# A change to a kernel

A Trainium2 kernel in Tile for eight cores. Each change is traced through the code before it is run; then its result is given, and at the end why.

## The inputs

From the reference program:

~~~python
kernel_name = 'mk_perceiver_d1_seqx_r4_394631'
~~~

The reference program's inputs, by name, type and shape, before any split over the cores:

~~~text
x: bfloat16 [128, 32, 256]
ctx_768: bfloat16 [128, 257, 192]
L0_xattn_Wq: bfloat16 [256, 512]
L0_xattn_Wk: bfloat16 [192, 512]
L0_xattn_Wv: bfloat16 [192, 512]
L0_xattn_Wo: bfloat16 [512, 256]
L0_xattn_bo: bfloat16 [256]
L0_attn_ln_g: bfloat16 [256]
L0_attn_ln_b: bfloat16 [256]
L0_attn_Wx: bfloat16 [256, 256]
L0_attn_Ww: bfloat16 [256, 256]
L0_attn_bw: bfloat16 [256]
L0_attn_Wk: bfloat16 [256, 256]
L0_attn_Wv: bfloat16 [256, 256]
L0_attn_Wr: bfloat16 [256, 256]
L0_attn_Wo: bfloat16 [256, 256]
L0_ffn_U1: bfloat16 [256, 64]
L0_ffn_V1: bfloat16 [64, 1024]
L0_ffn_b1: bfloat16 [1024]
L0_ffn_U2: bfloat16 [1024, 64]
L0_ffn_V2: bfloat16 [64, 256]
L0_ffn_b2: bfloat16 [256]
~~~

## The kernel

This version passes the check below.

~~~python
import numpy as np
import ml_dtypes
import concourse.bass as bass
from concourse import mybir
from concourse.libnrt import PhysicalAddress, get_dma_mask_from_physical, logical_to_physical_core_id
BF = mybir.dt.bfloat16
F32 = mybir.dt.float32
U32 = mybir.dt.uint32
AF = mybir.ActivationFunctionType
OP = mybir.AluOpType
EPS = 1e-5
LIM = 40.0
def input_shard_spec():
    s = ("core_a", "core_b", "hbm")
    return {"x": (s, None, None), "ctx_768": (s, None, None)}
def _consts():
    ident = np.eye(128)
    mr = np.zeros((128, 256))
    mk = np.zeros((128, 256))
    sel = np.zeros((128, 256))
    for b in range(4):
        o = 32 * b
        for i in range(16):
            t = 16 + i
            c = b * 16 + i
            mr[o + 16:o + t + 1, c] = -1
            sel[o + t, c] = -1
            mk[o + i + 1:o + 16, c] = -1
        for k in range(2):
            m = 8 + 16 * k
            for i in range(8):
                c = 64 + b * 16 + k * 8 + i
                mr[o + m:o + m + i + 1, c] = -1
                sel[o + m + i, c] = -1
                s = m - 8 + i
                mk[o + s + 1:o + m, c] = -1
        for t in range(32):
            m = (t // 8) * 8 + 4
            c = 128 + b * 32 + t
            sel[o + t, c] = -1
            if t >= m:
                mr[o + m:o + t + 1, c] = -1
                mk[o + m:o + t + 1, c] = 1
            else:
                mr[o + t + 1:o + m, c] = 1
                mk[o + t + 1:o + m, c] = -1
    big = np.concatenate([mr, mk, sel], axis=1)
    selz = np.zeros((128, 8, 64))
    maskl = np.zeros((128, 4, 32))
    maskv = np.zeros((128, 8))
    for h in range(8):
        selz[64, h] = 1
        for b in range(4):
            selz[96 + h * 4 + b, h] = 1
            maskl[96 + h * 4 + b, b] = 1
            for g in range(4):
                maskv[g * 32 + h * 4 + b, h] = 1
    maskk = np.zeros((128, 4, 8, 4))
    for t in range(4):
        for half in range(2):
            maskk[64 * half:64 * half + 64, t, 2 * t + half, :] = 1
    e0 = np.zeros((128, 128))
    e0[0] = 1
    allc = np.concatenate([ident, big, selz.reshape(128, 512), maskl.reshape(128, 128), maskv,
                           maskk.reshape(128, 128), e0], axis=1).astype(ml_dtypes.bfloat16)
    dm = np.zeros((128, 2, 32), np.float32)
    for b in range(4):
        for s in range(32):
            for t in range(s, (s // 8) * 8 + 8):
                dm[32 * b + s, :, t] = 1
    ind = np.zeros((128, 4, 2, 128))
    es = np.zeros((128, 4, 32))
    for p in range(128):
        h4, si = p // 32, p % 32
        es[p, :, si] = 1
        for b in range(4):
            for hh in range(2):
                ind[p, b, hh, 96 + (4 * hh + h4) * 4 + b] = 1
    safe = np.concatenate([ind.reshape(128, 1024), es.reshape(128, 128)], axis=1).astype(ml_dtypes.bfloat16)
    return allc, dm.reshape(128, 64), safe
def kernel(tc, ins, outs):
    nc = tc.nc
    out = outs[0]
    allc_np, dm_np, safe_np = _consts()
    allc_d = nc.inline_tensor(allc_np, name="allc_tbl")
    dm_d = nc.inline_tensor(dm_np, name="dm_tbl")
    safe_d = nc.inline_tensor(safe_np, name="safe_tbl")
    NCC = allc_np.shape[1]
    with tc.sbuf_pool(name="w", bufs=1) as wp, tc.sbuf_pool(name="a", bufs=2) as ap, \
            tc.psum_pool(name="ps", bufs=1) as pp:
        V, S, G, T = nc.vector, nc.scalar, nc.gpsimd, nc.tensor
        def W(shape, dt, name):
            return wp.tile(shape, dt, name=name)
        def MM(shape, dt, name, tag="ma"):
            return pp.tile(shape, dt, name=name, tag=tag, bufs=2)
        S.preload_act_table_set("natural_log_exp_and_others")
        x_sb = W([128, 4, 256], BF, "x_sb")
        xd = ins["x"][:, :, :].flatten_outer_dims().rearrange("(g p) d -> p g d", p=128)
        ident = W([128, 128], BF, "ident")
        wk = W([128, 2, 512], BF, "wk")
        wq = W([128, 2, 512], BF, "wq")
        nc.sync.dma_start(out=x_sb[:, 0], in_=xd[:, 0])
        nc.scalar.dma_start(out=ident[:], in_=allc_d[:, 0:128])
        nc.sync.dma_start(out=wq[:], in_=ins["L0_xattn_Wq"][:, :].rearrange("(k p) c -> p k c", p=128))
        nc.scalar.dma_start(out=wk[:, 0, :], in_=ins["L0_xattn_Wk"][0:128, :])
        nc.scalar.dma_start(out=wk[0:64, 1, :], in_=ins["L0_xattn_Wk"][128:192, :])
        ctx = W([128, 16, 2, 256], BF, "ctx")
        cd = ins["ctx_768"]
        q2 = W([128, 16, 8, 32], BF, "q2")
        cl = W([16, 256], BF, "cl")
        V.memset(cl[:, 192:256], 0.0)
        V.memset(wk[64:128, 1, :], 0.0)
        V.memset(ctx[:, 0:4, :, 192:256], 1.0)
        V.memset(q2[64:128, 0:4], 0.0)
        for b0 in range(4, 16, 4):
            G.memset(ctx[:, b0:b0 + 4, :, 192:256], 1.0)
        def load_ctx(g):
            n = 2 if g == 0 else 4
            for b in range(4 * g, 4 * g + 4, n):
                for j in range(2):
                    nc.sync.dma_start(out=ctx[:, b:b + n, j, 0:192],
                                      in_=cd[b:b + n, j:256:2, :].rearrange("b p d -> p b d"))
        load_ctx(0)
        nc.sync.dma_start(out=x_sb[:, 1:4], in_=xd[:, 1:4])
        nc.scalar.dma_start(out=cl[:, 0:192], in_=cd[:, 256, :])
        tb = W([128, 904], BF, "tb")
        nc.sync.dma_start(out=tb[:], in_=allc_d[:, 896:1800])
        klbd = W([128, 4, 4, 128], BF, "klbd")
        G.memset(klbd[:, :, :, 0:96], 0.0)
        wv1 = W([128, 512], BF, "wv1")
        nc.sync.dma_start(out=wv1[:], in_=ins["L0_xattn_Wv"][0:128, :])
        wv2 = W([128, 512], BF, "wv2")
        w2x = W([128, 4, 512], BF, "w2x")
        G.memset(wv2[64:128], 0.0)
        G.memset(w2x[64:96], 0.0)
        nc.sync.dma_start(out=wv2[0:64, :], in_=ins["L0_xattn_Wv"][128:192, :])
        nc.sync.dma_start(out=w2x[0:64], in_=ins["L0_xattn_Wv"][128:192, :].unsqueeze(1).to_broadcast([64, 4, 512]))
        wo = W([128, 4, 256], BF, "wo")
        nc.sync.dma_start(out=wo[:], in_=ins["L0_xattn_Wo"][:, :].rearrange("(t p) d -> p t d", p=128))
        bo = W([128, 256], BF, "bo")
        nc.sync.dma_start(out=bo[:], in_=ins["L0_xattn_bo"][:].partition_broadcast(128))
        load_ctx(1)
        ws = {}
        def load_ws(n):
            ws[n] = W([128, 2, 256], BF, "a" + n)
            nc.sync.dma_start(out=ws[n][:], in_=ins["L0_attn_" + n][:, :].rearrange("(k p) c -> p k c", p=128))
        for n in ("Wx", "Ww", "Wr"):
            load_ws(n)
        lng = W([128, 2], BF, "lng")
        lnb = W([128, 2], BF, "lnb")
        nc.sync.dma_start(out=lng[:], in_=ins["L0_attn_ln_g"][:].rearrange("(k p) -> p k", p=128))
        nc.sync.dma_start(out=lnb[:], in_=ins["L0_attn_ln_b"][:].rearrange("(k p) -> p k", p=128))
        bw = W([128, 256], BF, "bw")
        G.memset(bw[:], 0.0)
        nc.sync.dma_start(out=bw[0:1, :], in_=ins["L0_attn_bw"][:].unsqueeze(0))
        mm_ = W([128, 768], BF, "mm_")
        load_ws("Wk")
        load_ws("Wv")
        nc.sync.dma_start(out=mm_[:], in_=allc_d[:, 128:896])
        G.memset(q2[64:128, 4:16], 0.0)
        dm = W([128, 64], F32, "dm")
        nc.sync.dma_start(out=dm[:], in_=dm_d[:, :])
        load_ws("Wo")
        load_ctx(2)
        load_ctx(3)
        u1 = W([128, 2, 128], BF, "u1")
        v1 = W([65, 1024], BF, "v1")
        u2 = W([128, 8, 128], BF, "u2")
        v2 = W([65, 256], BF, "v2")
        PT = W([65, 4, 128], BF, "PT")
        QT = W([65, 4, 128], BF, "QT")
        def load_ffn():
            G.memset(u1[:], 0.0)
            G.memset(u2[:], 0.0)
            G.memset(PT[64:65], 1.0)
            G.memset(QT[64:65], 1.0)
            nc.gpsimd.dma_start(out=u1[:, :, 0:64], in_=ins["L0_ffn_U1"][:, :].rearrange("(k p) c -> p k c", p=128))
            nc.gpsimd.dma_start(out=v1[0:64, :], in_=ins["L0_ffn_V1"][:, :])
            nc.gpsimd.dma_start(out=v1[64:65, :], in_=ins["L0_ffn_b1"][:].unsqueeze(0))
            nc.gpsimd.dma_start(out=u2[:, :, 0:64], in_=ins["L0_ffn_U2"][:, :].rearrange("(k p) c -> p k c", p=128))
            nc.gpsimd.dma_start(out=v2[0:64, :], in_=ins["L0_ffn_V2"][:, :])
            nc.gpsimd.dma_start(out=v2[64:65, :], in_=ins["L0_ffn_b2"][:].unsqueeze(0))
        mrk = mm_[:, 0:512]
        msel = mm_[:, 512:768]
        selz = tb[:, 0:512].rearrange("p (h c) -> p h c", h=8)
        maskl = tb[:, 512:640]
        maskv = tb[:, 640:648]
        maskk = tb[:, 648:776].rearrange("p (t h b) -> p t h b", t=4, h=8)
        e0 = tb[:, 776:904]
        NB = 2
        K16 = [W([128, 2, 4, 32], BF, "K16_%d" % i) for i in range(NB)]
        K80 = [W([128, 2, 4, 32], BF, "K80_%d" % i) for i in range(NB)]
        K81 = [W([128, 2, 4, 32], BF, "K81_%d" % i) for i in range(NB)]
        Ac = [W([128, 2, 2, 32], BF, "Ac_%d" % i) for i in range(NB)]
        Abd = [W([128, 2, 2, 4, 32], BF, "Abd_%d" % i) for i in range(NB)]
        def rec_zero():
          for i in range(NB):
            for z in (K16[i], K80[i], K81[i], Ac[i], Abd[i]):
                G.memset(z[:], 0.0)
        mhalf = W([128, 1], F32, "mhalf")
        G.memset(mhalf[:], -0.5)
        def layernorm(src, dst, pre, fold2=False, pool=False):
            st = ap.tile([128, 6], F32, name=pre + "st")
            V.bn_stats(out=st[:], in_=src)
            mv = ap.tile([128, 2], F32, name=pre + "mv")
            V.bn_aggr(out=mv[:], in_=st[:])
            rs = ap.tile([128, 1], F32, name=pre + "rs")
            if pool:
                ve = ap.tile([128, 1], F32, name=pre + "ve")
                V.tensor_scalar(ve[:], mv[:, 1:2], EPS, None, OP.add)
                G.tensor_tensor(rs[:], ve[:], mhalf[:], OP.pow)
            else:
                lv = ap.tile([128, 1], F32, name=pre + "lv")
                vv = ap.tile([128, 1], F32, name=pre + "vv")
                if fold2:
                    V.tensor_scalar(vv[:], mv[:, 1:2], 1.0 + EPS, EPS * EPS, OP.mult, OP.add)
                else:
                    V.tensor_scalar(vv[:], mv[:, 1:2], EPS, None, OP.add)
                S.activation(lv[:], vv[:], AF.Ln)
                S.activation(rs[:], lv[:], AF.Exp, scale=-0.5)
            V.tensor_scalar(dst, src, mv[:, 0:1], rs[:], OP.subtract, OP.mult)
        qT = W([128, 4, 512], BF, "qT")
        q1 = W([128, 16, 8, 32], BF, "q1")
        wkT = W([128, 4, 256], BF, "wkT")
        def queries(g):
            xn = ap.tile([128, 256], BF, name="xn")
            layernorm(x_sb[:, g, :], xn[:], "l1")
            xnT_ps = MM([128, 2, 128], BF, "xnT_ps")
            for k in range(2):
                T.transpose(xnT_ps[:, k, :], xn[:, k * 128:(k + 1) * 128], ident[:])
            xnT = ap.tile([128, 2, 128], BF, name="xnT")
            V.tensor_copy(xnT[:], xnT_ps[:])
            if g == 0:
                wkT_ps = MM([128, 4, 2, 128], BF, "wkT_ps", tag="st")
                for t in range(4):
                    for k in range(2):
                        T.transpose(wkT_ps[:, t, k, :], wk[:, k, t * 128:(t + 1) * 128], ident[:])
                S.copy(wkT[:], wkT_ps[:].rearrange("p t k c -> p t (k c)"))
            q_ps = MM([128, 4, 128], F32, "q_ps")
            for t in range(4):
                for k in range(2):
                    T.matmul(q_ps[:, t, :], wq[:, k, t * 128:(t + 1) * 128], xnT[:, k, :], start=(k == 0), stop=(k == 1))
            qs = qT[:, :, g * 128:(g + 1) * 128]
            S.copy(qs, q_ps[:])
            if g == 0:
                pre["ct"] = ct_pair(0)
            for k in range(2):
                p1 = [MM([128, 4, 128], F32, "qp%d" % half) for half in range(2)]
                for t in range(4):
                    for half in range(2):
                        r = slice(64 * half, 64 * half + 64)
                        T.matmul(p1[half][:, t, :], wkT[r, t, k * 128:(k + 1) * 128], qs[r, t, :], start=True, stop=True)
                for half in range(2):
                    n = 128 if k == 0 else 64
                    o = (q1 if k == 0 else q2)[0:n, 4 * g:4 * g + 4, half:8:2, :].rearrange("p b t s -> p t b s")
                    i_ = p1[half][0:n].rearrange("p t (b s) -> p t b s", b=4)
                    e_ = (V.tensor_copy if half == 0 else S.copy)(o, i_)
                    if half == 0:
                        anchors["dve"] = e_
            if g == 0:
                pre["p"] = scores(0, pre["ct"][:, 0])
        clT = W([128, 2, 16], BF, "clT")
        def leftover():
            clT_ps = MM([128, 2, 16], BF, "clT_ps", tag="mr")
            for k in range(2):
                T.transpose(clT_ps[:, k, :], cl[:, k * 128:(k + 1) * 128], ident[0:16, 0:16])
            V.tensor_copy(clT[:], clT_ps[:])
            clTx = W([128, 2, 4, 8, 4], BF, "clTx")
            for k in range(2):
                V.tensor_copy(clTx[:, k], clT[:, k].rearrange("p (g b) -> p g b", g=4).unsqueeze(2).to_broadcast([128, 4, 8, 4]))
            kl_ps = MM([128, 4, 16], F32, "kl_ps", tag="mr")
            for t in range(4):
                for k in range(2):
                    T.matmul(kl_ps[:, t, :], wk[:, k, t * 128:(t + 1) * 128], clT[:, k, :], start=(k == 0), stop=(k == 1))
            kl = W([128, 4, 16], BF, "kl")
            V.tensor_copy(kl[:], kl_ps[:])
            for g in range(4):
                V.tensor_tensor(klbd[:, g, :, 96:128].rearrange("p t (h b) -> p t h b", h=8),
                                kl[:, :, 4 * g:4 * g + 4].unsqueeze(2).to_broadcast([128, 4, 8, 4]),
                                maskk, OP.mult)
            vl_ps = MM([128, 512], F32, "vl_ps", tag="mr")
            T.matmul(vl_ps[:], clTx[:, 0].rearrange("p g h b -> p (g h b)"), wv1[:], start=True, stop=False)
            T.matmul(vl_ps[:], clTx[:, 1].rearrange("p g h b -> p (g h b)"), wv2[:], start=False, stop=True)
            vl = W([128, 512], BF, "vl")
            V.tensor_tensor(vl[:].rearrange("p (h c) -> p h c", h=8), vl_ps[:].rearrange("p (h c) -> p h c", h=8),
                            maskv.unsqueeze(2).to_broadcast([128, 8, 64]), OP.mult)
            for g in range(4):
                nc.sync.dma_start(out=w2x[96:128, g, :], in_=vl[32 * g:32 * g + 32, :])
        lngf = W([128, 2], F32, "lngf")
        lnbf = W([128, 2], F32, "lnbf")
        wzr = W([128, 2, 512], BF, "wzr")
        xb = W([128, 4, 256], F32, "xb")
        def weights():
            G.tensor_copy(lngf[:], lng[:])
            G.tensor_copy(lnbf[:], lnb[:])
            wxT_ps = MM([128, 2, 2, 128], BF, "wxT_ps", tag="mr")
            for k in range(2):
                for m in range(2):
                    T.transpose(wxT_ps[:, m, k, :], ws["Wx"][:, k, m * 128:(m + 1) * 128], ident[:])
            wxT = W([128, 2, 256], BF, "wxT")
            V.tensor_copy(wxT[:], wxT_ps[:].rearrange("p m k c -> p m (k c)"))
            wxw_ps = MM([128, 2, 256], F32, "wxw_ps", tag="mr")
            for k in range(2):
                for m in range(2):
                    T.matmul(wxw_ps[:, k, :], wxT[:, m, k * 128:(k + 1) * 128], ws["Ww"][:, m, :], start=(m == 0), stop=(m == 1))
            V.tensor_copy(wzr[:, :, 0:256], wxw_ps[:])
            G.tensor_scalar(wzr[:, :, 256:512], ws["Wr"][:], -1.0, None, OP.mult)
        osb = W([128, 4, 256], BF, "osb")
        def left_scores(g, U2, safe=None):
            sl = MM([128, 128], F32, "sl")
            for t in range(4):
                T.matmul(sl[:], klbd[:, g, t, :], qT[:, t, g * 128:(g + 1) * 128], start=(t == 0),
                         stop=(t == 3 and safe is None))
            pl = ap.tile([128, 128], BF, name="pl")
            if safe is None:
                S.activation(pl[96:128], sl[96:128], AF.Exp, scale=0.125)
            else:
                for b in range(4):
                    for hh in range(2):
                        for i in range(2):
                            nmE = ap.tile([128, 128], BF, name="nmE")
                            V.tensor_scalar(nmE[:], safe[:, 1024:1152], nmx[:, b, hh, i:i + 1], None, OP.mult)
                            T.matmul(sl[:], safe[:, (b * 2 + hh) * 128:(b * 2 + hh + 1) * 128], nmE[:], start=False,
                                     stop=(b == 3 and hh == 1 and i == 1))
                slm = ap.tile([128, 128], F32, name="slm")
                V.tensor_tensor(slm[96:128], sl[96:128], maskl[96:128], OP.mult)
                S.activation(pl[96:128], slm[96:128], AF.Exp, scale=0.125)
            plm = ap.tile([128, 128], BF, name="plm")
            G.tensor_tensor(plm[96:128], pl[96:128], maskl[96:128], OP.mult)
            G.tensor_copy(U2[96:128], plm[96:128].unsqueeze(1).to_broadcast([32, 8, 128]))
        nmx = W([128, 4, 2, 2], F32, "nmx")
        acc = W([128, 512], F32, "acc")
        G.memset(acc[:], 0.0)
        ones = W([128, 128], BF, "ones")
        G.memset(ones[:], 1.0)
        def row_max(bb, ctT):
            dg = ap.tile([128, 2, 2, 256], BF, name="dg")
            V.memset(dg[:], 0.0)
            for hh in range(2):
                rm = MM([128, 264], F32, "rm", tag="mr")
                for k in range(2):
                    T.matmul(rm[:, 0:256], (q1 if k == 0 else q2)[:, bb, 4 * hh:4 * hh + 4].rearrange("p h s -> p (h s)"),
                             ctT[:, k, :], start=(k == 0), stop=(k == 1))
                for k in range(2):
                    T.matmul(rm[:, 256:257], (q1 if k == 0 else q2)[:, bb, 4 * hh:4 * hh + 4].rearrange("p h s -> p (h s)"),
                             clT[:, k, bb:bb + 1], start=(k == 0), stop=(k == 1))
                m = ap.tile([128, 1], F32, name="m")
                V.reduce_max(out=m[:], in_=rm[:, 0:257], axis=mybir.AxisListType.X)
                nm = nmx[:, bb % 4, hh]
                hi = ap.tile([128, 1], BF, name="hi")
                V.tensor_scalar(hi[:], m[:], -1.0, None, OP.mult)
                V.tensor_copy(nm[:, 0:1], hi[:])
                V.tensor_tensor(nm[:, 1:2], m[:], nm[:, 0:1], OP.add)
                V.tensor_scalar(nm[:, 1:2], nm[:, 1:2], -1.0, None, OP.mult)
                for i in range(2):
                    V.tensor_scalar(dg[:, hh, i, hh * 128:hh * 128 + 128], ident[:], nm[:, i:i + 1], None, OP.mult)
            return dg
        def ct_pair(bb):
            ct_ps = pp.tile([128, 2, 2, 256], BF, name="ct_ps", tag="ct", bufs=1)
            ctT2 = ap.tile([128, 2, 2, 256], BF, name="ctT2", bufs=3)
            for b2 in range(2):
                for j in range(2):
                    for k in range(2):
                        T.transpose(ct_ps[:, b2, k, j * 128:(j + 1) * 128],
                                    ctx[:, bb + b2, j, k * 128:(k + 1) * 128], ident[:])
            anchors["dve"] = V.tensor_copy(ctT2[:], ct_ps[:])
            return ctT2
        def scores(bb, ctT, safe=None):
            dg = None if safe is None else row_max(bb, ctT)
            st = pp.tile([128, 2, 256], F32, name="st", tag="st", bufs=2)
            for j in range(2):
                for k in range(2):
                    anchors["pe"] = T.matmul(st[:, j, :], ctT[:, k, j * 128:(j + 1) * 128],
                                             (q1 if k == 0 else q2)[:, bb].rearrange("p h s -> p (h s)"),
                                             start=(k == 0), stop=(k == 1 and safe is None))
                if safe is not None:
                    for i in range(4):
                        T.matmul(st[:, j, :], ones[:], dg[:, i // 2, i % 2, :], start=False, stop=(i == 3))
            pT = ap.tile([128, 2, 256], BF, name="pT", bufs=3)
            anchors["act"] = S.activation(pT[:], st[:], AF.Exp, scale=0.125)
            return pT
        anchors, pre = {}, {}
        def attention(g, hook=None, safe=None):
            if safe is None:
                G.tensor_tensor(xb[:, g, :], x_sb[:, g, :], bo[:], OP.add)
            U1 = ap.tile([128, 8, 128], BF, name="U1")
            U2 = ap.tile([128, 8, 128], BF, name="U2")
            for b in range(4):
                bb = 4 * g + b
                if b % 2 == 0:
                    ctT2 = pre.pop("ct", None) or ct_pair(bb)
                pT = pre.pop("p", None) or scores(bb, ctT2[:, b % 2], safe)
                u = pp.tile([128, 2, 256], F32, name="u", tag="u", bufs=1)
                for j in range(2):
                    T.matmul(u[:, 0, :], ctx[:, bb, j, 0:128], pT[:, j, :], start=(j == 0), stop=(j == 1))
                for j in range(2):
                    T.matmul(u[0:96, 1, :], ctx[:, bb, j, 128:224], pT[:, j, :], start=(j == 0), stop=(j == 1))
                V.tensor_copy(U1[:, :, b * 32:(b + 1) * 32], u[:, 0, :].rearrange("p (h s) -> p h s", h=8))
                S.copy(U2[0:96, :, b * 32:(b + 1) * 32], u[0:96, 1, :].rearrange("p (h s) -> p h s", h=8))
                if hook is not None:
                    hook(b)
                if b == 2 and safe is None:
                    left_scores(g, U2)
            if safe is not None:
                left_scores(g, U2, safe)
            o_ps = MM([128, 4, 128], F32, "o_ps")
            z_ps = MM([128, 4, 128], F32, "z_ps")
            for t in range(4):
                for half in range(2):
                    h = 2 * t + half
                    T.matmul(z_ps[64 * half:64 * half + 64, t, :], selz[:, h, :], U2[:, h, :], start=True, stop=True)
            for t in range(4):
                for half in range(2):
                    h = 2 * t + half
                    o = o_ps[64 * half:64 * half + 64, t, :]
                    T.matmul(o, wv1[:, h * 64:(h + 1) * 64], U1[:, h, :], start=True, stop=False)
                    T.matmul(o, w2x[:, g, h * 64:(h + 1) * 64], U2[:, h, :], start=False, stop=True)
            rz = ap.tile([128, 4, 128], F32, name="rz")
            lz = ap.tile([128, 4, 128], F32, name="lz")
            S.activation(lz[:], z_ps[:], AF.Ln)
            S.activation(rz[:], lz[:], AF.Exp, scale=-1.0)
            if safe is None:
                lc = ap.tile([128, 512], F32, name="lc")
                lzf = lz[:].rearrange("p t c -> p (t c)")
                G.tensor_scalar(lc[:], lzf, LIM, -LIM, OP.min, OP.max)
                G.tensor_tensor(lc[:], lc[:], lzf, OP.subtract)
                G.tensor_tensor(lc[:], lc[:], lc[:], OP.mult)
                G.tensor_tensor(acc[:], acc[:], lc[:], OP.add)
            oT = ap.tile([128, 4, 128], BF, name="oT")
            V.tensor_tensor(oT[:], o_ps[:], rz[:], OP.mult)
            y_ps = MM([128, 256], F32, "y_ps")
            for t in range(4):
                T.matmul(y_ps[:], oT[:, t, :], wo[:, t, :], start=(t == 0), stop=(t == 3))
            x1 = ap.tile([128, 256], F32, name="x1", bufs=4)
            V.tensor_tensor(x1[:], y_ps[:], xb[:, g, :], OP.add)
            return x1
        def recurrence(g, x1, hook=None):
            i = g % NB
            tag = "mr" if g < 3 else "ma"
            xn2 = ap.tile([128, 256], BF, name="xn2")
            layernorm(x1[:], xn2[:], "l2", fold2=True)
            t_ps = MM([128, 2, 128], BF, "t_ps", tag=tag)
            for k in range(2):
                T.transpose(t_ps[:, k, :], xn2[:, k * 128:(k + 1) * 128], ident[:])
            xT = ap.tile([128, 2, 128], BF, name="xT")
            for k in range(2):
                V.tensor_scalar(xT[:, k, :], t_ps[:, k, :], lngf[:, k:k + 1], lnbf[:, k:k + 1], OP.mult, OP.add)
            zr_ps = MM([128, 512], F32, "zr_ps", tag=tag)
            for k in range(2):
                T.matmul(zr_ps[:], xT[:, k, :], wzr[:, k, :], start=(k == 0), stop=False)
            T.matmul(zr_ps[:, 0:256], e0, bw[:], start=False, stop=True)
            ee = ap.tile([128, 512], F32, name="ee")
            S.activation(ee[:], zr_ps[:], AF.Exp)
            lw = ap.tile([128, 512], BF, name="lw")
            S.activation(lw[:], ee[:], AF.Ln, bias=1.0)
            ll = ap.tile([128, 512], BF, name="ll")
            V.tensor_scalar(ll[:], lw[:], 20.0, None, OP.min)
            kv_ps = MM([128, 512], F32, "kv_ps", tag=tag)
            for c in range(2):
                for k in range(2):
                    T.matmul(kv_ps[:, c * 128:(c + 1) * 128], ws["Wk"][:, k, c * 128:(c + 1) * 128], xT[:, k, :],
                             start=(k == 0), stop=(k == 1))
            for k in range(2):
                T.matmul(kv_ps[:, 256:512], xT[:, k, :], ws["Wv"][:, k, :], start=(k == 0), stop=(k == 1))
            kv = ap.tile([128, 512], BF, name="kv")
            S.copy(kv[:], kv_ps[:])
            v = kv[:, 256:512]
            RE = ap.tile([128, 2, 512], BF, name="RE")
            for c in range(2):
                ex = MM([128, 512], F32, "ex", tag=tag)
                T.matmul(ex[:], ll[:, c * 128:(c + 1) * 128], mrk, start=True, stop=False)
                T.matmul(ex[:, 0:256], ll[:, 256 + c * 128:256 + (c + 1) * 128], msel, start=False, stop=True)
                last = S.activation(RE[:, c, :], ex[:], AF.Exp)
            if hook is not None:
                hook(last)
            R = RE[:, :, 0:256]
            kk = kv[:, 0:256].rearrange("p (c b s) -> p c b s", c=2, b=4)
            Kd = ap.tile([128, 2, 4, 32], BF, name="Kd")
            e8 = RE[:, :, 320:384].rearrange("p c (b k s) -> p c b k s", b=4, k=2)
            V.tensor_tensor(K16[i][:, :, :, 0:16], kk[:, :, :, 0:16],
                            RE[:, :, 256:320].rearrange("p c (b s) -> p c b s", b=4), OP.mult)
            V.tensor_tensor(K80[i][:, :, :, 0:8], kk[:, :, :, 0:8], e8[:, :, :, 0, :], OP.mult)
            V.tensor_tensor(K81[i][:, :, :, 16:24], kk[:, :, :, 16:24], e8[:, :, :, 1, :], OP.mult)
            V.tensor_tensor(Kd[:], kk, RE[:, :, 384:512].rearrange("p c (b s) -> p c b s", b=4), OP.mult)
            At = [MM([128, 2, 2, 32], F32, "At%d" % half, tag=tag) for half in range(2)]
            for b in range(4):
                for c in range(2):
                    for half in range(2):
                        r = slice(64 * half, 64 * half + 64)
                        od = At[half][32 * b:32 * b + 32, 0, c, :]
                        dd = At[half][32 * b:32 * b + 32, 1, c, :]
                        T.matmul(od[:, 16:32], K16[i][r, c, b, :], R[r, c, b * 16:b * 16 + 16], start=True, stop=False,
                                 tile_position=(64 * half, 32 * b), skip_group_check=True)
                        T.matmul(od[:, 24:32], K81[i][r, c, b, :], R[r, c, 64 + b * 16 + 8:64 + b * 16 + 16], start=False,
                                 stop=True, tile_position=(64 * half, 32 * b), skip_group_check=True)
                        T.matmul(od[:, 8:16], K80[i][r, c, b, :], R[r, c, 64 + b * 16:64 + b * 16 + 8], start=True, stop=True,
                                 tile_position=(64 * half, 32 * b), skip_group_check=True)
                        T.matmul(dd, Kd[r, c, b, :], R[r, c, 128 + b * 32:128 + b * 32 + 32], start=True, stop=True,
                                 tile_position=(64 * half, 32 * b), skip_group_check=True)
            for half in range(2):
                V.tensor_copy(Ac[i][:, half, :, 8:32], At[half][:, 0, :, 8:32])
                V.copy_predicated(Ac[i][:, half], dm[:].bitcast(U32).rearrange("p (c t) -> p c t", c=2), At[half][:, 1])
            for b in range(4):
                q = slice(32 * b, 32 * b + 32)
                V.tensor_copy(Abd[i][q, :, :, b, :], Ac[i][q])
            g_ps = MM([128, 2, 128], F32, "g_ps", tag=tag)
            for c in range(2):
                for half in range(2):
                    h = 2 * c + half
                    T.matmul(g_ps[64 * half:64 * half + 64, c, :], v[:, h * 64:(h + 1) * 64],
                             Abd[i][:, half, c].rearrange("p b t -> p (b t)"), start=True, stop=True)
            gT = ap.tile([128, 2, 128], BF, name="gT")
            (V.tensor_copy if g == 3 else S.copy)(gT[:], g_ps[:])
            y_ps = MM([128, 256], F32, "y2_ps", tag=tag)
            for c in range(2):
                T.matmul(y_ps[:], gT[:, c, :], ws["Wo"][:, c, :], start=(c == 0), stop=(c == 1))
            x2 = ap.tile([128, 256], F32, name="x2", bufs=4)
            V.tensor_tensor(x2[:], y_ps[:], x1[:], OP.add)
            return x2
        def norm3(g, x2):
            xn3 = ap.tile([128, 256], BF, name="xn3", bufs=4)
            layernorm(x2[:], xn3[:], "l3", pool=(g == 3))
            return xn3
        def rmsT(g, xn3, x3T):
            t_ps = MM([128, 2, 128], BF, "t3_ps", tag="st" if g == 2 else "mr" if g < 2 else "ma")
            for k in range(2):
                T.transpose(t_ps[:, k, :], xn3[:, k * 128:(k + 1) * 128], ident[:])
            V.tensor_copy(x3T[:, :, g * 128:(g + 1) * 128], t_ps[:])
        def ffn(g0, n, mid, x3T, tags=("u", "ct", "st", "st")):
            bufs = {"u": 1, "ct": 1}
            N = 128 * n
            F = 4 // n if n < 4 else 1
            p_ps = pp.tile([128, 512], F32, name="p_ps", tag=tags[0], bufs=bufs.get(tags[0], 2))
            for k in range(2):
                T.matmul(p_ps[:, 0:N], u1[:, k, :], x3T[:, k, g0 * 128:g0 * 128 + N], start=(k == 0), stop=(k == 1))
            PTf = PT[:, g0:g0 + n].rearrange("p g t -> p (g t)")
            V.tensor_copy(PTf[0:64, :], p_ps[0:64, 0:N])
            q_ps = pp.tile([128, 512], F32, name="fq_ps", tag=tags[1], bufs=bufs.get(tags[1], 2))
            for f0 in range(0, 8, F):
                h_ps = MM([128, F, N], F32, "h_ps", tag=tags[2])
                H = ap.tile([128, F, N], BF, name="H%d" % n, bufs=3)
                for f in range(F):
                    T.matmul(h_ps[:, f, :], v1[:, (f0 + f) * 128:(f0 + f + 1) * 128], PTf, start=True, stop=True)
                S.activation(H[:], h_ps[:], AF.Gelu_apprx_tanh)
                for f in range(F):
                    T.matmul(q_ps[:, 0:N], u2[:, f0 + f, :], H[:, f, :], start=(f0 + f == 0), stop=(f0 + f == 7))
            V.tensor_copy(QT[0:64, g0:g0 + n].rearrange("p g t -> p (g t)"), q_ps[0:64, 0:N])
            for g in range(g0, g0 + n):
                y_ps = MM([128, 256], F32, "y3_ps", tag=tags[3])
                T.matmul(y_ps[:], QT[:, g, :], v2[:], start=True, stop=True)
                V.tensor_tensor(osb[:, g, :], y_ps[:], mid[g][:], OP.add)
        x3T = W([128, 2, 512], BF, "x3T")
        od = out[:, :, :].flatten_outer_dims().rearrange("(r g p) f -> p g r f", r=8, g=4)
        with tc.block(schedule_with_timeline_sim=True):
            with tc.manual_schedule(engines={mybir.EngineType.PE, mybir.EngineType.Activation, mybir.EngineType.DVE}):
                queries(0)
            with tc.issue_after(anchors["pe"].ins), tc.issue_after(anchors["act"].ins), tc.issue_after(anchors["dve"].ins):
                mid, nrm, mark, x1s = [], {}, [], {}
                for g in range(4):
                    def hook(b, g=g):
                        if b == 1:
                            if g < 3:
                                queries(g + 1)
                            if g == 0:
                                leftover()
                            if g == 1:
                                load_ffn()
                        if (g, b) == (0, 3):
                            rec_zero()
                            weights()
                    order = ((0,), (1,), (), (2, 3))
                    x1s[g] = attention(g, hook)
                    for r in order[g]:
                        mid.append(recurrence(r, x1s[r], mark.append))
                        if r < 3:
                            nrm[r] = norm3(r, mid[r])
                            rmsT(r, nrm[r], x3T)
                nrm[3] = norm3(3, mid[3])
                rmsT(3, nrm[3], x3T)
                ffn(3, 1, mid, x3T, ("ma", "mr", "ma", "mr"))
                with tc.issue_after(mark[-1].ins):
                    ffn(0, 3, mid, x3T)
                okp = W([128, 1], F32, "okp")
                V.tensor_reduce(out=okp[:], in_=acc[:], op=OP.add, axis=mybir.AxisListType.X)
        every = W([128, 7, 1024], BF, "every")
        oks = W([128, 8], F32, "oks")
        okb = W([128, 8], BF, "okb")
        with tc.collective(replica_groups=[list(range(8))], shared_outs=[every[:], oks[:]], sems=5) as cc:
            cc.remote_dma_broadcast_einops(oks[:].unsqueeze(2), okp[:], remote_sem=cc.sems[4], repeat="R p f -> S p R f")
            cc.wait_inc(cc.sems[4], 16, acquire=[oks[:]])
            V.tensor_copy(okb[:], oks[:])
            for arm in tc.SwitchCoreId([mybir.EngineType.Pool, mybir.EngineType.SP], n=128):
                rank = arm.logical % 8
                base = arm.logical - rank
                phys = logical_to_physical_core_id(base)
                if rank:
                    pa = PhysicalAddress.from_phys(phys)
                    for g in range(4):
                        cc.remote_dma(every[:, rank - 1, g * 256:(g + 1) * 256], osb[:, g, :], remote_sem=cc.sems[g],
                                      pid=pa.pnc, routing_id=pa.rid,
                                      dma_engine_mask=get_dma_mask_from_physical(arm.pa.phys, phys))
                else:
                    cc.wait_entry_barrier(synchronizes=[every[:]])
                    for g in range(4):
                        inc = sum(bin(get_dma_mask_from_physical(logical_to_physical_core_id(base + r), phys)).count("1")
                                  for r in range(1, 8))
                        cc.wait_inc(cc.sems[g], inc, acquire=[every[:, :, g * 256:(g + 1) * 256]])
                        nc.sync.dma_start(out=od[:, g, 0], in_=osb[:, g, :])
                        nc.sync.dma_start(out=od[:, g, 1:8], in_=every[:, :, g * 256:(g + 1) * 256])
        ok_ps = MM([128, 8], F32, "ok_ps", tag="mr")
        T.matmul(ok_ps[:], ones[:], okb[:], start=True, stop=True)
        okm = W([128, 1], F32, "okm")
        V.tensor_reduce(out=okm[:], in_=ok_ps[:], op=OP.add, axis=mybir.AxisListType.X)
        bad = W([128, 1], mybir.dt.int32, "bad")
        V.tensor_scalar(bad[:], okm[:], 0.0, 0.5, OP.is_le, OP.is_lt)
        flag = nc.values_load(bad[0:1, 0:1], min_val=0, max_val=1)
        with tc.If(flag != 0, preferred_fallthrough_block=False):
            safe = W([128, 1152], BF, "safe")
            nc.sync.dma_start(out=safe[:], in_=safe_d[:, :])
            mid2 = []
            for g in range(4):
                x1 = attention(g, None, safe)
                mid2.append(recurrence(g, x1))
                rmsT(g, norm3(g, mid2[g]), x3T)
            ffn(0, 3, mid2, x3T)
            ffn(3, 1, mid2, x3T)
            all8 = W([128, 8, 1024], BF, "all8")
            with tc.collective(replica_groups=[list(range(8))], shared_outs=[all8[:]], sems=6) as cc:
                cc.remote_dma_broadcast_einops(all8[:], osb[:].rearrange("p g f -> p (g f)"), remote_sem=cc.sems[5],
                                               repeat="R p f -> S p R f")
                cc.wait_inc(cc.sems[5], 16, acquire=[all8[:]])
            for g in range(4):
                nc.sync.dma_start(out=od[:, g], in_=all8[:, :, g * 256:(g + 1) * 256])
~~~

## The check

Each version is built for the chip and then run in the instruction-level simulator with its race detector on. The run must end, and the outputs must be finite and agree with the reference within bounds. A version can fail by a data race, a semaphore race, a deadlock, NaN or inf, wrong values, a read of memory that it has not written, or a refusal by the build. The simulator fills memory that was never written with NaN and refuses most reads of bytes that still belong to an earlier tile. Tile gives a tile its slot at its first write; tiles of one tag take their slots in the order in which the code first writes them, while other ready work may be reordered; a deadlock over slots is found when the kernel is built. The race detector takes semaphore waits and drains, with what follows from them, as order. Queue order serves between TensorE's matmuls and transposes, except in the row-tile case below; on another engine it does not order a compute instruction's write after an earlier compute instruction's read, whatever the distance. It also counts as data races, when nothing orders them, two engines on one PSUM bank and 32-partition quadrant, reads included; two matmuls from different row tiles of one tiling mode into one bank and quadrant; and two Pool instructions in which different Q7 cores both read or both write the same 16 partitions, the cores being counted from each operand's start partition. A wait on an engine's compute instruction covers its earlier compute instructions. Most reads of SBUF or PSUM bytes last written under another tensor's name are refused, padding included.

## Change 1, to the kernel above

~~~diff
--- before.py
+++ after.py
@@ -399,7 +399,7 @@
                 S.copy(U2[0:96, :, b * 32:(b + 1) * 32], u[0:96, 1, :].rearrange("p (h s) -> p h s", h=8))
                 if hook is not None:
                     hook(b)
-                if b == 2 and safe is None:
+                if b == (3 if g == 0 else 2) and safe is None:
                     left_scores(g, U2)
             if safe is not None:
                 left_scores(g, U2, safe)
@@ -558,17 +558,17 @@
                 mid, nrm, mark, x1s = [], {}, [], {}
                 for g in range(4):
                     def hook(b, g=g):
-                        if b == 1:
+                        if b == (3 if g == 0 else 1):
                             if g < 3:
                                 queries(g + 1)
                             if g == 0:
                                 leftover()
                             if g == 1:
                                 load_ffn()
-                        if (g, b) == (0, 3):
+                        if (g, b) == (1, 0):
                             rec_zero()
                             weights()
-                    order = ((0,), (1,), (), (2, 3))
+                    order = ((), (0,), (1,), (2, 3))
                     x1s[g] = attention(g, hook)
                     for r in order[g]:
                         mid.append(recurrence(r, x1s[r], mark.append))
~~~

### Trace

1. Hunk 1 moves `left_scores(0, U2)` from b=2 to b=3 in attention(0): tag "ma" tile `sl`, `pl`, `plm`, rows 96:128 of U2. Hunk 2a moves `queries(1)` and `leftover()` from (0,1) to (0,3): tags "ma" and "mr", `clT`, `klbd`, `w2x[96:128]`. Hunk 2b moves `rec_zero()` and `weights()` from (0,3) to (1,0): Pool memsets, `lngf`, `lnbf`, `wzr`, tag "mr". Hunk 2c makes the order (), (0), (1), (2,3): recurrence 0 follows attention(1) and recurrence 1 follows attention(2).

2. Does `left_scores(0)` read `klbd` columns 96:128 before they are written? At b=3 the text runs `hook(b)` first, which runs `leftover()` and its four `V.tensor_tensor(klbd[:, g, :, 96:128]...`. Only then comes `if b == (3 if g == 0 else 2)`. Columns 0:96 come from the early `G.memset(klbd...)`. The writers precede the reader, so Tile records the dependency.

3. Are U2 and w2x complete before the output matmuls of group 0? Rows 0:96 of U2 come from `S.copy` for b=0..3, and rows 96:128 from the `G.tensor_copy` in left_scores at b=3. The z and o matmuls follow the loop. `w2x[96:128, g, :]` is written by the DMA in leftover at (0,3), `w2x[64:96]` by the Pool memset, and 0:64 by a load. All 128 rows are written ahead of `w2x[:, 0, ...]`.

4. Queries: group 1 needs `q1[:, 4:8]`, `q2[:, 4:8]` and `qT` columns 128:256. `queries(1)` at (0,3) writes them, before attention(1) at bb=4. `queries(2)` stays at (1,1) and `queries(3)` at (2,1); for g=3 no call is made. `pre` is filled only when g is 0, in the manual block, and popped at b=0 of attention(0).

5. Can tag "ma" lock up? Its order at g=0 is now xnT_ps, q_ps, qp0, qp1, qp0, qp1, sl, o_ps, z_ps, y_ps over two slots. Before, sl also followed the qp tiles. No tile is held across more than one later allocation: o_ps and z_ps are live as a pair, y_ps waits for one of them, and `rz`/`oT` release both without a newer "ma" tile. There is no cycle.

6. Tag "mr": leftover gives clT_ps, kl_ps, vl_ps; weights at (1,0) gives wxT_ps, wxw_ps; recurrence 0 after attention(1) gives t_ps, zr_ps, kv_ps, ex, ex, At0, At1, g_ps, y2_ps; then t3_ps. Each is consumed by code before its slot's next user. At0 and At1 are the only pair that must coexist, and two slots hold them. Row tiles 0 and 64 write separate halves; a slot's next matmul waits for the copies out of it, so the different row tiles stay ordered.

7. Does recurrence 0 see its constants? `wzr`, `lngf`, `lnbf` and the zeroed K16, K80, K81, Ac, Abd come at (1,0), and recurrence 0 is emitted after all of attention(1). Recurrence 2 reuses index 0 and 3 reuses index 1, as `i = g % NB`; the zero bands remain, since each round writes the same columns.

8. Longer lives: x1s[0] now survives attention(1), and x1s[1] survives attention(2). `x1` has bufs=4 and four tiles in all, so none waits for a release. `x2` and `xn3` also have 4. At g=3 the loop runs 2 then 3, so `mid` is still ordered 0..3, `nrm[2]` exists, and `mark[-1]` is recurrence 3.

9. Pool cores: could the shifted memsets pair with partition-offset Pool instructions? rec_zero's memsets start at partition 0 and left_scores' Pool lines keep operand starts of 96, both as in the kernel before the change, which passes, so the move brings in no new kind of pair; the tensor_copy's read of plm across the two instructions is core for core. The Trainium skill warns only where a different core wrote the partitions.

10. load_ffn stays at (1,1), ahead of any ffn. No allocation is new, only its place, so space does not grow.

11. No fault was found. The riskiest access is the read of `klbd` by `left_scores(0)`, closed by `hook(b)` standing before the `if b == (3 if g == 0 else 2)` line. The forecast is a pass, with slight doubt over the scheduler's reordering.

Verdict before the run: it passes the check (chance of passing: 91 in 100).

### Result

The version passed the check.

## Why change 1 passed

A near version read memory that it had not written, or went out of bounds:

~~~text
concourse.bass_interp.WorkerFailure: Worker process crashed during simulation: 1 (exit code 1), 2 (exit code 1), 3 (exit code 1), 4 (exit code 1), 5 (exit code 1), 6 (exit code 1), 7 (exit code 1), 8 (exit code 1)
Worker 1 raised RuntimeError: Attempt to read data for sbuf tensor lngf_197 (id: 52) accessed memory that's uninitialized
(The other workers' errors are in this exception's `raised`, and on stderr.)
~~~

From that version to this one:

~~~diff
--- before.py
+++ after.py
@@ -569,5 +569,5 @@
                             rec_zero()
                             weights()
-                    order = ((0,), (1,), (), (2, 3))
+                    order = ((), (0,), (1,), (2, 3))
                     x1s[g] = attention(g, hook)
                     for r in order[g]:
~~~

It holds because recurrence 0 comes after its constants are written. `weights()` moved to `(g, b) == (1, 0)`, so `G.tensor_copy(lngf[:], lng[:])`, `lnbf` and `wzr` are written inside attention(1); `rec_zero()` moved with it. `recurrence` reads `lngf[:, k:k + 1]` when it scales `t_ps` into `xT`. The line that keeps it right is `order = ((), (0,), (1,), (2, 3))`: at g=0 no recurrence is emitted, and recurrence 0 follows attention(1).

The near version has the same late `weights()` but `order = ((0,), (1,), (), (2, 3))`. Recurrence 0 then follows attention(0), one attention before `weights()` is called. Its message names `lngf_197` as uninitialized, and `lngf` is the first of the constants from `weights()` that recurrence reads.

The rule comes from the check's text and the message: most reads of memory never written are refused. Code order matters because Tile tracks dependencies through the history of accesses, so a write that comes later in the code cannot supply an earlier read. Another moved producer, `leftover()`, keeps its place ahead of its reader: `hook(b)` stands before the call of `left_scores(g, U2)` in the same trip. The simulator pass settles nothing about the chip.

The trace in hindsight. The forecast was right. Step 7 decided it: the constants come at (1,0) and recurrence 0 is emitted after attention(1), the point the near version broke. Step 11 instead ranked the `klbd` read as riskiest; no run shows that one failing.
Step 4 is false in part: "writes them" covers `q2[:, 4:8]`, but `queries(1)` writes only partitions 0:64 there; 64:128 come from `G.memset(q2[64:128, 4:16], 0.0)`.
Step 8 is false in "four tiles in all": the main block makes four `x1` tiles, and the `tc.If` arm makes four more through `attention(g, None, safe)`, eight in the code. The four in the main block do fit `bufs=4`.
Step 5 is false in two details: `z_ps` is written before `o_ps`, so it takes its slot first, and its only reader, which releases it, is the `lz` activation, not `rz`. Neither makes a cycle.
The result settles the doubt over the scheduler's reordering for this run.

To carry over. When the setup of a pipelined stage is moved to a later hook, check that the table deciding where the stage is emitted moved too, by finding the stage's first read of each constant, such as `lngf`, and its writer.
